# A change to a kernel

A Trainium2 kernel in Tile for eight cores. Each change is traced through the code before it is run; then its result is given, and at the end why.

## The inputs

From the reference program:

~~~python
kernel_name = 'mk_adj_preln_d1_adj_r2_e1ec0a'
_drawn_inputs = setup_float32
def setup_float32(seed: int=0):
    np.random.seed(seed)
    _w = jnp.asarray
    def _rec_inputs():
        import jax
        import jax.numpy as jnp
        _gk = jax.random.key(0)
        x = -0.0002928 + 1 * jax.random.normal(jax.random.fold_in(_gk, 1), (2048, 256), jnp.float32)
        _a = jax.random.bernoulli(jax.random.fold_in(_gk, 2), 0.00390625, (2048, 2048))
        _a = jnp.logical_or(_a, jnp.swapaxes(_a, -1, -2))
        _a = jnp.logical_or(_a, jnp.eye(2048, dtype=bool))
        _af = _a.astype(jnp.float32)
        adj = _af
        return (x, adj)
    x, adj = _rec_inputs()
    def _L0_gnn_setup():
        import jax, jax.numpy as jnp
        import numpy as np
        N = 4096
        D = 256
        L = 2
        NEG_SLOPE = 0.01
        def _gat_layer(x, W, adj):
            proj = x @ W
            Wh, Ws = jnp.split(proj, 2, axis=-1)
            scores = Wh @ Ws.T
            a = jax.nn.softmax(scores, axis=-1) * adj
            out = a @ Wh
            out = out + x
            return jax.nn.leaky_relu(out, NEG_SLOPE)
        key = jax.random.key(0)
        k1, k2, k3 = jax.random.split(key, 3)
        inputs = jax.random.normal(k1, (N, D), dtype=jnp.float32)
        adj = jax.random.randint(k2, (N, N), 0, 2).astype(jnp.float32)
        W_stack = jax.random.normal(k3, (L, D, 2 * D), dtype=jnp.float32) * (1.0 / np.sqrt(D))
        return {'inputs': inputs, 'adj': adj, 'W_stack': W_stack}
    _L0_gnn_all = _L0_gnn_setup()
    _L0_gnn_in = {k: v for k, v in _L0_gnn_all.items() if k in ('W_stack',)}
    del _L0_gnn_all
    return {'x': x, 'adj': adj, 'L0_gnn_W_stack': _L0_gnn_in['W_stack']}
def setup_float32(seed=0):
    import zlib
    import numpy as np
    out = dict(_drawn_inputs(seed))
    spreads = {}
    factors = {}
    for name, (base, spread) in spreads.items():
        noise = np.random.default_rng([zlib.crc32(name.encode()), seed]).standard_normal(out[name].shape)
        drawn = base * np.exp(spread * noise) if base else spread * noise
        out[name] = jnp.asarray(drawn.astype(out[name].dtype))
    for name, factor in factors.items():
        out[name] = (out[name] * factor).astype(out[name].dtype)
    return out
def setup_inputs():
    return {k: jnp.asarray(v).astype(jnp.bfloat16) for k, v in setup_float32(0).items()}
~~~

## The kernel

This version passes the check below.

~~~python
import concourse.bass as bass
from concourse import mybir
from concourse.libnrt import PhysicalAddress
from concourse.masks import make_identity
from concourse.replica_groups import get_dma_mask_from_physical, logical_to_physical_core_id
ALU = mybir.AluOpType
ACTF = mybir.ActivationFunctionType
AX = mybir.AxisListType.X
BF = mybir.dt.bfloat16
F32 = mybir.dt.float32
ET = mybir.EngineType
NC = 8
D = 256
N = 2048
EPS = 1e-5
SLOPE = 0.01
WARM = 7
ORDER = """
st0:V ag0:V ln0:A rs0:A fill@z0 st1:V hp0:V ag1:V ln1:A rs1:A tp00@t0 hn00:V wt0@t1 hts00:V wh0@s0 whT0:A hp1:V
tp01@t0 hts01:V w2T:A wh1@s1 whT1:A g00@s0 vp00@t0 gt00:A vp01@t1 g01@s1 Sa@s0 fill@z1 vs00:V gt01:A vs01:A
Sb@s1 Ma:V Mb:V at00@t0 fill@z1 m00:V Xa:A atc00:V Xb:A at01@t1 atc01:A Ta@t0 Ka:V Sd@s0 r00:V Md:V wt1@t0
Qa@z0 ri00:V dh00:V wTc:A Sc@s1 at10@t1 Mc:V dg00:V atc10:A Tb@t0 m01:V Pa@z1 dl00:V Kb:V Xc:A hn01:V at11@t1
atc11:V D00 Tc@t0 Xd:A Pb Kc:V R0@t1 Td@t0 r01:V dg01:V ri01:V Rs0:A dh01:V u0:V dl01:V apm@t1 Qc@z0 hts10:V
Kd:V Pc@z1 D01 R1@t0 apc:A g10@t1 Pd Rs1:A gt10:V Se@s1 u1:V hts11:V Me:V g11@t0 gt11:A vp10@t1 vs10:V Sf@s0
tn0@t0 Xe:A Mf:V Xf:A Te@t1 Ke:V Sg@s1 vp11@t1 Sh@s0 Mg:V vs11:A m10:V Xg:A Mh:V m11:V Tf@t1 hn10:A Pe@z0 Tg@t0
f11:A Kf:V Pf@z1 Kg:V Xh:A Th@t1 f10:A r10:V za1:V r11:V za0:A ri10:V rj10:V dg10:V Pg@z0 D10 I10 Kh:V rl0:A
tn1@t0 ri11:V Ph@z1 rj11:V ya0:V y0:V dg11:V hn11:A I11 D11 rl1:A ya1:V y1:V
"""
BLOCKS = dict(a=(0, 0, 0), b=(0, 0, 1), c=(0, 1, 0), d=(0, 1, 1),
              e=(1, 0, 0), f=(1, 1, 0), g=(1, 0, 1), h=(1, 1, 1))
def input_shard_spec():
    rows = (("core_a", "core_b", "hbm"), None)
    return {"x": rows, "adj": rows}
def kernel(tc, ins, outs):
    nc = tc.nc
    x, adj, w = ins["x"], ins["adj"], ins["L0_gnn_W_stack"]
    out = outs[0]
    v, act, pe, gp = nc.vector, nc.scalar, nc.tensor, nc.gpsimd
    def after(inst, earlier):
        tc.add_manual_dep(inst.ins, earlier.ins.name,
                          mybir.DependencyInfo(mybir.DependencyClass.Sync, mybir.DependencyReason.DATA),
                          reason="exchange first")
    order = []
    for word in ORDER.split():
        word, _, eng = word.partition(":")
        name, _, slot = word.partition("@")
        order.append((name, slot, eng))
    place = {name: k for k, (name, _, _) in enumerate(order)}
    with (
        tc.sbuf_pool(name="const", bufs=1) as cp,
        tc.psum_pool(name="ps", bufs=1) as pp,
    ):
        def sb(shape, dt, name):
            return cp.tile(shape, dt, name=name)
        ident = sb([128, 128], BF, "ident")
        ones = sb([128, 128], BF, "ones")
        warm = sb([128, 512], BF, "warm")
        epsb = sb([128, 1], F32, "epsb")
        x_sb = [sb([128, D], BF, f"x_sb{t}") for t in range(2)]
        w_sb = [sb([128, 2, 512], BF, f"w_sb{l}") for l in range(2)]
        adj_sb = [sb([128, N], BF, f"adj_sb{i}") for i in range(2)]
        adjT = [[sb([128, 8, 128], BF, f"adjT{i}{p}") for p in range(2)] for i in range(2)]
        hT_send = [[sb([128, 2, 128], BF, f"hTs{l}{t}") for t in range(2)] for l in range(2)]
        hT_all = [[sb([128, 8, 2, 128], BF, f"hTa{l}{t}") for t in range(2)] for l in range(2)]
        v_send = [[sb([128, D], BF, f"vs{l}{t}") for t in range(2)] for l in range(2)]
        v_all = [[sb([128, 8, D], BF, f"va{l}{t}") for t in range(2)] for l in range(2)]
        gT = [[sb([128, 2, 128], BF, f"gT{l}{t}") for t in range(2)] for l in range(2)]
        h_nat = [[sb([128, D], BF, f"h{l}{t}") for t in range(2)] for l in range(2)]
        y_send = [sb([128, D], BF, f"ys{t}") for t in range(2)]
        y_all = [sb([128, NC - 1, D], BF, f"ya{t}") for t in range(2)]
        w2T = sb([128, 2, D], BF, "w2T")
        wT = sb([128, 4, D], BF, "wT")
        a_sb = sb([128, 2, D], BF, "a_sb")
        hp = [sb([128, D], BF, f"hp{t}") for t in range(2)]
        whT = [sb([128, 2, 128], BF, f"whT{t}") for t in range(2)]
        st = [sb([128, 6], F32, f"st{t}") for t in range(2)]
        mv = [sb([128, 2], F32, f"mv{t}") for t in range(2)]
        rs = [sb([128, 1], F32, f"rs{t}") for t in range(2)]
        q = {}
        for l in range(2):
            for i in range(2):
                s = f"{l}{i}"
                q[l, i] = dict(
                    nm=sb([128, 2], F32, "nm" + s), m=sb([128, 1], F32, "m" + s), rr=sb([128, 2], F32, "rr" + s),
                    f=sb([128, 1], F32, "f" + s), rb=sb([128, 1], BF, "rb" + s), ri=sb([128, 1], F32, "ri" + s),
                    rj=sb([128, 1], F32, "rj" + s), dg=sb([128, 128], BF, "dg" + s), dh=sb([128, 128], BF, "dh" + s),
                    dl=sb([128, 128], BF, "dl" + s), R=sb([128, 128], F32, "R" + s), u=sb([128, 2, 128], F32, "u" + s),
                    za=sb([128, D], BF, "za" + s), rl=sb([128, D], F32, "rl" + s), y1=sb([128, D], F32, "y1" + s),
                )
        e_sb = {n: sb([128, 8, 128], BF, "e_" + n) for n in BLOCKS}
        p_sb = {n: sb([128, 8, 128], BF, "p_" + n) for n in BLOCKS}
        shared = [t[:] for l in range(2) for t in hT_all[l] + v_all[l]] + [t[:] for t in y_all]
        wv = w.rearrange("l (k p) e -> p l k e", p=128)
        nc.sync.dma_start(out=x_sb[0][:], in_=x[0:128, :])
        act.dma_start(out=x_sb[1][:], in_=x[128:256, :])
        nc.sync.dma_start(out=w_sb[0][:], in_=wv[:, 0])
        nc.sync.dma_start(out=adj_sb[0][:], in_=adj[0:128, :])
        late = [nc.sync.dma_start(out=w_sb[1][:], in_=wv[:, 1]),
                nc.sync.dma_start(out=adj_sb[1][:], in_=adj[128:256, :])]
        v.memset(warm[:], 0.0)
        v.memset(epsb[:], EPS)
        v.memset(ones[:], 1.0)
        for t in range(2):
            v.memset(y_all[t][:], 0.0)
        make_identity(nc, ident[:])
        act.preload_act_table_set("natural_log_exp_and_others")
        ps = {}
        def pt(slot, shape, dt, name):
            ps[name] = pp.tile(shape, dt, tag=slot, name=name)
            return ps[name]
        def evac(eng, dst, src):
            return act.copy(dst, src) if eng == "A" else v.tensor_copy(dst, src)
        with (
            tc.collective(replica_groups=[list(range(NC))], shared_outs=shared, sems=10) as cc,
            tc.manual_schedule(engines={ET.PE, ET.Activation, ET.DVE}),
        ):
            sems = list(cc.sems)
            def bcast(dst, src, pattern="R p f -> S p R f"):
                s = sems.pop(0)
                inc = cc.remote_dma_broadcast_einops(dst[:], src[:], remote_sem=s, repeat=pattern)
                cc.wait_inc(s, inc, acquire=[dst[:]])
            fills = [0]
            def do_fill(slot, eng):
                fills[0] += 1
                wps = pt(slot, [128, 512], F32, f"wps{fills[0]}")
                for _ in range(WARM if fills[0] == 1 else 1):
                    pe.matmul(wps[:], warm[:, 0:128], warm[:], start=True, stop=True)
            def do_st(slot, eng, t):
                v.bn_stats(st[t][:], x_sb[t][:])
            def do_ag(slot, eng, t):
                v.bn_aggr(mv[t][:], st[t][:])
            def do_ln(slot, eng, t):
                act.activation(rs[t][:], mv[t][:, 1:2], ACTF.Ln, bias=epsb[:])
            def do_rs(slot, eng, t):
                act.activation(rs[t][:], rs[t][:], ACTF.Exp, scale=-0.5)
            def do_hp(slot, eng, t):
                v.tensor_scalar(hp[t][:], x_sb[t][:], mv[t][:, 0:1], rs[t][:], ALU.subtract, ALU.mult)
            def do_tp0(slot, eng, t):
                tp = pt(slot, [128, 2, 128], BF, f"tp{t}")
                for k in range(2):
                    pe.transpose(tp[:, k, :], hp[t][:, k * 128:(k + 1) * 128], ident[:])
            def relu_to(eng, dst, src):
                if eng == "A":
                    act.activation(dst, src, ACTF.Relu)
                else:
                    v.tensor_scalar(dst, src, 0.0, None, ALU.max)
            def do_hts0(slot, eng, t):
                relu_to(eng, hT_send[0][t][:], ps[f"tp{t}"][:])
                bcast(hT_all[0][t], hT_send[0][t], "R p k f -> S p R k f")
            def do_hn0(slot, eng, t):
                relu_to(eng, h_nat[0][t][:], hp[t][:])
            def do_wt0(slot, eng):
                wt = pt(slot, [128, 2, D], BF, "wt0")
                for ec in range(2):
                    for dc in range(2):
                        pe.transpose(wt[:, ec, dc * 128:(dc + 1) * 128],
                                     w_sb[0][:, dc, 256 + ec * 128: 384 + ec * 128], ident[:])
            def do_w2T(slot, eng):
                evac(eng, w2T[:], ps["wt0"][:])
            def do_wh(slot, eng, t):
                wh = pt(slot, [128, 2, 128], F32, f"wh{t}")
                for ec in range(2):
                    for k in range(2):
                        pe.matmul(wh[:, ec, :], w_sb[0][:, k, ec * 128:(ec + 1) * 128],
                                  hT_send[0][t][:, k, :], start=(k == 0), stop=(k == 1))
            def do_whT(slot, eng, t):
                evac(eng, whT[t][:], ps[f"wh{t}"][:])
            def do_g0(slot, eng, t):
                g = pt(slot, [128, 2, 128], F32, f"g0{t}")
                for dc in range(2):
                    for k in range(2):
                        pe.matmul(g[:, dc, :], w2T[:, k, dc * 128:(dc + 1) * 128],
                                  whT[t][:, k, :], start=(k == 0), stop=(k == 1))
            def vp(slot, l, t):
                z = pt(slot, [128, D], F32, f"vp{l}{t}")
                for k in range(2):
                    pe.matmul(z[:], hT_send[l][t][:, k, :], w_sb[l][:, k, 0:256], start=(k == 0), stop=(k == 1))
            def vs(eng, l, t):
                last = evac(eng, v_send[l][t][:], ps[f"vp{l}{t}"][:])
                bcast(v_all[l][t], v_send[l][t])
                if l == 0:
                    for d in late:
                        after(d, last)
            def do_wt1(slot, eng):
                wt = pt(slot, [128, 4, D], BF, "wt1")
                for half in range(2):
                    for ec in range(2):
                        for dc in range(2):
                            pe.transpose(
                                wt[:, half * 2 + ec, dc * 128:(dc + 1) * 128],
                                w_sb[1][:, dc, half * 256 + ec * 128: half * 256 + ec * 128 + 128], ident[:])
            def do_wTc(slot, eng):
                evac(eng, wT[:], ps["wt1"][:])
            def do_apm(slot, eng):
                a = pt(slot, [128, 2, D], F32, "apm")
                for dc in range(2):
                    for ec in range(2):
                        pe.matmul(a[:, dc, :], wT[:, ec, dc * 128:(dc + 1) * 128], wT[:, 2 + ec, :],
                                  start=(ec == 0), stop=(ec == 1))
            def do_apc(slot, eng):
                evac(eng, a_sb[:], ps["apm"][:])
            def do_g1(slot, eng, t):
                g = pt(slot, [128, 2, 128], F32, f"g1{t}")
                for dc in range(2):
                    for k in range(2):
                        pe.matmul(g[:, dc, :], a_sb[:, k, dc * 128:(dc + 1) * 128],
                                  hT_send[1][t][:, k, :], start=(k == 0), stop=(k == 1))
            def gt(eng, l, t):
                evac(eng, gT[l][t][:], ps[f"g{l}{t}"][:])
            def at(slot, i, p):
                adj_v = adj_sb[i][:].rearrange("p (r q j) -> p q r j", r=8, q=2)
                a = pt(slot, [128, 8, 128], BF, f"at{i}{p}")
                for r in range(8):
                    pe.transpose(a[:, r, :], adj_v[:, p, r, :], ident[:])
            def atc(eng, i, p):
                evac(eng, adjT[i][p][:], ps[f"at{i}{p}"][:])
            def do_S(slot, eng, n):
                l, i, p = BLOCKS[n]
                s = pt(slot, [128, 8, 128], F32, f"s_{n}")
                for half in range(2):
                    for k in range(2):
                        pe.matmul(s[:, half * 4:half * 4 + 4, :], gT[l][i][:, k, :],
                                  hT_all[l][p][:, half * 4:half * 4 + 4, k, :],
                                  start=(k == 0), stop=(k == 1))
            def do_M(slot, eng, n):
                l, i, p = BLOCKS[n]
                v.tensor_reduce(q[l, i]["nm"][:, p:p + 1], ps[f"s_{n}"][:].rearrange("p a b -> p (a b)"),
                                AX, ALU.max, negate=True)
            def m(l, i):
                s = q[l, i]
                v.tensor_tensor(s["m"][:], s["nm"][:, 0:1], s["nm"][:, 1:2], ALU.min)
            def do_X(slot, eng, n):
                l, i, p = BLOCKS[n]
                s = q[l, i]
                bias = s["nm"][:, 0:1] if l == 1 and p == 0 else s["m"][:]
                act.activation(e_sb[n][:], ps[f"s_{n}"][:], ACTF.Exp, bias=bias, accum_out=s["rr"][:, p:p + 1])
            def do_T(slot, eng, n):
                t = pt(slot, [128, 8, 128], BF, f"t_{n}")
                for r in range(8):
                    pe.transpose(t[:, r, :], e_sb[n][:, r, :], ident[:])
            def do_K(slot, eng, n):
                l, i, p = BLOCKS[n]
                v.tensor_tensor(p_sb[n][:], ps[f"t_{n}"][:], adjT[i][p][:], ALU.mult)
            def do_Q(slot, eng, n):
                pt(slot, [128, 128], F32, f"z0{BLOCKS[n][1]}0")
            def do_P(slot, eng, n):
                l, i, p = BLOCKS[n]
                if l == 0:
                    if p == 0:
                        pt(slot, [128, 128], F32, f"z0{i}1")
                    last = p == 1 and place[f"P{n}"] > place[f"D0{i}"]
                    for dh in range(2):
                        for r in range(8):
                            pe.matmul(ps[f"z0{i}{dh}"][:], v_all[0][p][:, r, dh * 128:(dh + 1) * 128], p_sb[n][:, r, :],
                                      start=(p == 0 and r == 0), stop=(last and r == 7))
                else:
                    z = pt(slot, [128, D], F32, f"z1{i}{p}")
                    for r in range(8):
                        pe.matmul(z[:], p_sb[n][:, r, :], v_all[1][p][:, r, :], start=(r == 0), stop=(p == 0 and r == 7))
            def r_(l, i):
                s = q[l, i]
                with nc.allow_low_precision("the same rounded sum scales the residual and divides the result"):
                    if l == 0:
                        v.tensor_tensor(s["rb"][:], s["rr"][:, 0:1], s["rr"][:, 1:2], ALU.add)
                    else:
                        v.scalar_tensor_tensor(s["rb"][:], s["rr"][:, 0:1], s["f"][:], s["rr"][:, 1:2],
                                               ALU.mult, ALU.add)
            def ri(l, i):
                v.reciprocal(q[l, i]["ri"][:], q[l, i]["rb"][:])
            def rj(l, i):
                v.tensor_scalar(q[l, i]["rj"][:], q[l, i]["ri"][:], SLOPE, None, ALU.mult)
            def dg(l, i):
                v.tensor_tensor(q[l, i]["dg"][:], ident[:], q[l, i]["rb"][:].to_broadcast([128, 128]), ALU.mult)
            def dh(l, i):
                v.tensor_scalar(q[l, i]["dh"][:], ident[:], q[l, i]["ri"][:], None, ALU.mult)
            def dl(l, i):
                s = q[l, i]
                v.scalar_tensor_tensor(s["dl"][:], ident[:], s["ri"][:], s["dh"][:], ALU.mult, ALU.subtract)
            def do_R(slot, eng, i):
                r = pt(slot, [128, 128], F32, f"R{i}")
                pe.matmul(r[:], ones[:], q[0, i]["dh"][:], start=True, stop=False)
                pe.matmul(r[:], ones[:], q[0, i]["dl"][:], start=False, stop=True)
            def do_Rs(slot, eng, i):
                evac(eng, q[0, i]["R"][:], ps[f"R{i}"][:])
            def D_(l, i):
                s = q[l, i]
                if l == 0:
                    last = place[f"D0{i}"] > place["P" + "bd"[i]]
                    for k in range(2):
                        pe.matmul(ps[f"z0{i}{k}"][:], h_nat[0][i][:, k * 128:(k + 1) * 128], s["dg"][:],
                                  start=False, stop=last)
                else:
                    pe.matmul(ps[f"z1{i}1"][:], s["dg"][:], h_nat[1][i][:], start=False,
                              stop=place[f"D1{i}"] > place[f"I1{i}"])
            def I_(l, i):
                pe.matmul(ps[f"z1{i}1"][:], ident[:], q[1, i]["za"][:], start=False,
                          stop=place[f"I1{i}"] > place[f"D1{i}"])
            def do_u(slot, eng, i):
                s = q[0, i]
                for k in range(2):
                    v.tensor_tensor(s["u"][:, k, :], ps[f"z0{i}{k}"][:], s["R"][:], ALU.mult)
            def do_hts1(slot, eng, i):
                s = q[0, i]
                v.scalar_tensor_tensor(hT_send[1][i][:], s["u"][:], SLOPE, s["u"][:], ALU.mult, ALU.max)
                bcast(hT_all[1][i], hT_send[1][i], "R p k f -> S p R k f")
            def do_tn(slot, eng, i):
                t = pt(slot, [128, 2, 128], BF, f"tn{i}")
                for k in range(2):
                    pe.transpose(t[:, k, :], hT_send[1][i][:, k, :], ident[:])
            def do_hn1(slot, eng, i):
                evac(eng, h_nat[1][i][:], ps[f"tn{i}"][:].rearrange("p a b -> p (a b)"))
            def f_(l, i):
                s = q[l, i]
                act.activation(s["f"][:], s["nm"][:, 0:1], ACTF.Exp, bias=s["m"][:], scale=-1.0)
            def do_za(slot, eng, i):
                s, z = q[1, i], ps[f"z1{i}0"]
                if eng == "A":
                    act.activation(s["za"][:], z[:], ACTF.Copy, scale=s["f"][:])
                else:
                    v.tensor_scalar(s["za"][:], z[:], s["f"][:], None, ALU.mult)
            def do_rl(slot, eng, i):
                act.activation(q[1, i]["rl"][:], ps[f"z1{i}1"][:], ACTF.Relu, scale=q[1, i]["ri"][:])
            def do_ya(slot, eng, i):
                s = q[1, i]
                v.scalar_tensor_tensor(s["y1"][:], ps[f"z1{i}1"][:], s["rj"][:], x_sb[i][:], ALU.mult, ALU.add)
            def do_y(slot, eng, i):
                s = q[1, i]
                v.scalar_tensor_tensor(y_send[i][:], s["rl"][:], 1.0 - SLOPE, s["y1"][:], ALU.mult, ALU.add)
                s = sems.pop(0)
                for arm in tc.SwitchCoreId([ET.Pool]):
                    rank = arm.logical % NC
                    node = arm.node_id_4
                    base = arm.logical - rank
                    phys = [logical_to_physical_core_id(base + r, node) for r in range(NC)]
                    masks = [get_dma_mask_from_physical(phys[r], phys[0]) for r in range(NC)]
                    if rank == 0:
                        cc.wait_inc(s, sum(k.bit_count() for k in masks[1:]), acquire=[y_all[i][:]])
                    else:
                        root = PhysicalAddress.from_phys(phys[0], node)
                        cc.remote_dma(y_all[i][:, rank - 1, :], y_send[i][:], remote_sem=s,
                                      pid=root.pnc, routing_id=root.rid, dma_engine_mask=masks[rank])
                ov = out.rearrange("(r t p) d -> p t r d", r=8, t=2)
                act.dma_start(out=ov[:, i, 0], in_=y_send[i][:])
                nc.sync.dma_start(out=ov[:, i, 1:], in_=y_all[i][:])
            pair = lambda fn: (lambda slot, eng, l, i: fn(l, i))
            steps = dict(
                fill=do_fill, st=do_st, ag=do_ag, ln=do_ln, rs=do_rs, hp=do_hp, tp0=do_tp0, hts0=do_hts0, hn0=do_hn0,
                wt0=do_wt0, w2T=do_w2T, wh=do_wh, whT=do_whT, g0=do_g0, g1=do_g1, wt1=do_wt1, wTc=do_wTc,
                apm=do_apm, apc=do_apc, R=do_R, Rs=do_Rs, u=do_u, hts1=do_hts1, tn=do_tn, hn1=do_hn1, za=do_za,
                rl=do_rl, ya=do_ya, y=do_y,
                vp0=lambda slot, eng, t: vp(slot, 0, t), vp1=lambda slot, eng, t: vp(slot, 1, t),
                vs0=lambda slot, eng, t: vs(eng, 0, t), vs1=lambda slot, eng, t: vs(eng, 1, t),
                gt0=lambda slot, eng, t: gt(eng, 0, t), gt1=lambda slot, eng, t: gt(eng, 1, t),
                at=lambda slot, eng, i, p: at(slot, i, p), atc=lambda slot, eng, i, p: atc(eng, i, p),
                m=pair(m), r=pair(r_), ri=pair(ri), rj=pair(rj), dg=pair(dg), dh=pair(dh), dl=pair(dl),
                D=pair(D_), I=pair(I_), f=pair(f_),
                S=do_S, M=do_M, X=do_X, T=do_T, K=do_K, P=do_P, Q=do_Q,
            )
            for name, slot, eng in order:
                if name in steps:
                    steps[name](slot, eng)
                    continue
                if name[:-1] in steps and name[-1] in BLOCKS:
                    steps[name[:-1]](slot, eng, name[-1])
                    continue
                head = name.rstrip("0123456789")
                digits = name[len(head):]
                for cut in range(len(digits)):
                    fn = steps.get(head + digits[:cut])
                    nargs = len(digits) - cut
                    if fn is not None and fn.__code__.co_argcount == 2 + nargs:
                        break
                else:
                    raise ValueError(name)
                fn(slot, eng, *map(int, digits[cut:]))
~~~

## The check

Each version is built for the chip and then run in the instruction-level simulator with its race detector on. The run must end, and the outputs must be finite and agree with the reference within bounds. A version can fail by a data race, a semaphore race, a deadlock, NaN or inf, wrong values, a read of memory that it has not written, or a refusal by the build. The simulator fills memory that was never written with NaN and refuses most reads of bytes that still belong to an earlier tile. Tile gives a tile its slot at its first write; tiles of one tag take their slots in the order in which the code first writes them, while other ready work may be reordered; a deadlock over slots is found when the kernel is built. The race detector takes semaphore waits and drains, with what follows from them, as order. Queue order serves between TensorE's matmuls and transposes, except in the row-tile case below; on another engine it does not order a compute instruction's write after an earlier compute instruction's read, whatever the distance. It also counts as data races, when nothing orders them, two engines on one PSUM bank and 32-partition quadrant, reads included; two matmuls from different row tiles of one tiling mode into one bank and quadrant; and two Pool instructions in which different Q7 cores both read or both write the same 16 partitions, the cores being counted from each operand's start partition. A wait on an engine's compute instruction covers its earlier compute instructions. Most reads of SBUF or PSUM bytes last written under another tensor's name are refused, padding included.

## Change 1, to the kernel above

~~~diff
--- before.py
+++ after.py
@@ -16,15 +16,19 @@
 SLOPE = 0.01
 WARM = 7
 ORDER = """
-st0:V ag0:V ln0:A rs0:A fill@z0 st1:V hp0:V ag1:V ln1:A rs1:A tp00@t0 hn00:V wt0@t1 hts00:V wh0@s0 whT0:A hp1:V
-tp01@t0 hts01:V w2T:A wh1@s1 whT1:A g00@s0 vp00@t0 gt00:A vp01@t1 g01@s1 Sa@s0 fill@z1 vs00:V gt01:A vs01:A
-Sb@s1 Ma:V Mb:V at00@t0 fill@z1 m00:V Xa:A atc00:V Xb:A at01@t1 atc01:A Ta@t0 Ka:V Sd@s0 r00:V Md:V wt1@t0
-Qa@z0 ri00:V dh00:V wTc:A Sc@s1 at10@t1 Mc:V dg00:V atc10:A Tb@t0 m01:V Pa@z1 dl00:V Kb:V Xc:A hn01:V at11@t1
-atc11:V D00 Tc@t0 Xd:A Pb Kc:V R0@t1 Td@t0 r01:V dg01:V ri01:V Rs0:A dh01:V u0:V dl01:V apm@t1 Qc@z0 hts10:V
-Kd:V Pc@z1 D01 R1@t0 apc:A g10@t1 Pd Rs1:A gt10:V Se@s1 u1:V hts11:V Me:V g11@t0 gt11:A vp10@t1 vs10:V Sf@s0
-tn0@t0 Xe:A Mf:V Xf:A Te@t1 Ke:V Sg@s1 vp11@t1 Sh@s0 Mg:V vs11:A m10:V Xg:A Mh:V m11:V Tf@t1 hn10:A Pe@z0 Tg@t0
-f11:A Kf:V Pf@z1 Kg:V Xh:A Th@t1 f10:A r10:V za1:V r11:V za0:A ri10:V rj10:V dg10:V Pg@z0 D10 I10 Kh:V rl0:A
-tn1@t0 ri11:V Ph@z1 rj11:V ya0:V y0:V dg11:V hn11:A I11 D11 rl1:A ya1:V y1:V
+fill@u4 st0:V fill@u7 ag0:V ln0:A st1:V rs0:A ag1:V ln1:A rs1:A hp0:V tp00@u0 wt0@u1 hts00:V hn00:V w2T:A
+wh0@u2 whT0:A hp1:V tp01@u3 at00@u4 g00@u5 vp00@u6 gt00:A hts01:V vp01@u7 vs01:A wh1@u0 vs00:V whT1:A Aax@u1
+Sax Aay@u2 g01@u3 atc00:V Say Max:V Abx@u5 Aby@u6 May:V gt01:A Sby Mby:V Adx@u7 Sbx Ady@u0 Acx@u4 Mbx:V m00:V
+at01@u3 Sdy Xay:A atc01:V Sdx Mdx:V Acy@u3 Scx Mdy:V Scy Xax:A Qa@u2 Xbx:A Mcx:V Ta@u1 Ka:V wt1@u5 Xby:A r00:V
+Tb@u6 wTc:A Mcy:V m01:V ri00:V Pa@u1 Xcy:A Xcx:A hn01:A at10@u5 Qc@u3 Kb:V dh00:V Pby dl00:V R0@u6 dg00:V
+atc10:V Rs0:A Xdy:A D00y Tc@u4 at11@u6 Xdx:A u0y:V hts10y:V atc11:A Kc:V apm@u5 apc:A Pbx r01:V Td@u1 D00x
+ri01:V dg01:V dh01:V dl01:V u0x:V Pc@u0 D01y R1@u4 Kd:V Pdx hts10x:V D01x g10@u7 Pdy Rs1:V u1x:V hts11x:V
+gt10:A Aex@u6 Sex u1y:V hts11y:V Aey@u5 Sey Mex:V vp11@u2 Mey:V vs11:A mA0:V Xex:A g11@u1 Agx@u4 Agy@u3 Sgy
+tn0@u7 gt11:V Mgy:V Sgx vp10@u0 Mgx:V Afx@u2 Sfx Mfx:V vs10:A Afy@u1 Xey:A Sfy m10:V Ahy@u6 Te@u0 hn10:A Mfy:V
+tn1@u5 Ahx@u7 Ke:V Xgy:A Shx mA1:V Shy Mhx:V Xgx:A Tgy@u3 Tgx@u0 Kgy:V ry0:V Pe@u4 Xfx:A Xfy:A rx0:V Mhy:V
+Kgx:V Tf@u2 f10:A za0:A m11:V r10:V ri10:V dg10:V rx1:V Kf:V rj10:V Pgx@u3 I10x D10x Pgy@u1 ya0x:V D10y Xhx:A
+Thx@u0 I10y yb0x:V Xhy:A ry1:V Khx:V f11:A Thy@u4 hn11:A r11:V Khy:V yb0y:V y0x:V dg11:V Pf@u7 ri11:V za1:A
+ya0y:V Phx@u2 D11x rj11:V I11x y0y:V Phy@u6 I11y yb1x:V ya1x:V y1x:V D11y yb1y:V ya1y:V y1y:V
 """
 BLOCKS = dict(a=(0, 0, 0), b=(0, 0, 1), c=(0, 1, 0), d=(0, 1, 1),
               e=(1, 0, 0), f=(1, 1, 0), g=(1, 0, 1), h=(1, 1, 1))
@@ -61,13 +65,13 @@
         adj_sb = [sb([128, N], BF, f"adj_sb{i}") for i in range(2)]
         adjT = [[sb([128, 8, 128], BF, f"adjT{i}{p}") for p in range(2)] for i in range(2)]
         hT_send = [[sb([128, 2, 128], BF, f"hTs{l}{t}") for t in range(2)] for l in range(2)]
-        hT_all = [[sb([128, 8, 2, 128], BF, f"hTa{l}{t}") for t in range(2)] for l in range(2)]
+        hT_all = [[[sb([128, 8, 128], BF, f"hTa{l}{t}{k}") for k in range(2)] for t in range(2)] for l in range(2)]
         v_send = [[sb([128, D], BF, f"vs{l}{t}") for t in range(2)] for l in range(2)]
         v_all = [[sb([128, 8, D], BF, f"va{l}{t}") for t in range(2)] for l in range(2)]
         gT = [[sb([128, 2, 128], BF, f"gT{l}{t}") for t in range(2)] for l in range(2)]
         h_nat = [[sb([128, D], BF, f"h{l}{t}") for t in range(2)] for l in range(2)]
-        y_send = [sb([128, D], BF, f"ys{t}") for t in range(2)]
-        y_all = [sb([128, NC - 1, D], BF, f"ya{t}") for t in range(2)]
+        y_send = [[sb([128, 128], BF, f"ys{t}{h}") for h in range(2)] for t in range(2)]
+        y_all = [[sb([128, NC - 1, 128], BF, f"ya{t}{h}") for h in range(2)] for t in range(2)]
         w2T = sb([128, 2, D], BF, "w2T")
         wT = sb([128, 4, D], BF, "wT")
         a_sb = sb([128, 2, D], BF, "a_sb")
@@ -81,15 +85,16 @@
             for i in range(2):
                 s = f"{l}{i}"
                 q[l, i] = dict(
-                    nm=sb([128, 2], F32, "nm" + s), m=sb([128, 1], F32, "m" + s), rr=sb([128, 2], F32, "rr" + s),
+                    nm=sb([128, 4], F32, "nm" + s), mA=sb([128, 1], F32, "mA" + s), m=sb([128, 1], F32, "m" + s), rr=sb([128, 4], F32, "rr" + s), rx=sb([128, 1], F32, "rx" + s), ry=sb([128, 1], F32, "ry" + s),
                     f=sb([128, 1], F32, "f" + s), rb=sb([128, 1], BF, "rb" + s), ri=sb([128, 1], F32, "ri" + s),
                     rj=sb([128, 1], F32, "rj" + s), dg=sb([128, 128], BF, "dg" + s), dh=sb([128, 128], BF, "dh" + s),
                     dl=sb([128, 128], BF, "dl" + s), R=sb([128, 128], F32, "R" + s), u=sb([128, 2, 128], F32, "u" + s),
-                    za=sb([128, D], BF, "za" + s), rl=sb([128, D], F32, "rl" + s), y1=sb([128, D], F32, "y1" + s),
+                    za=sb([128, D], BF, "za" + s), ya=sb([128, 2, 128], BF, "ya" + s), yb=sb([128, 2, 128], BF, "yb" + s),
                 )
         e_sb = {n: sb([128, 8, 128], BF, "e_" + n) for n in BLOCKS}
         p_sb = {n: sb([128, 8, 128], BF, "p_" + n) for n in BLOCKS}
-        shared = [t[:] for l in range(2) for t in hT_all[l] + v_all[l]] + [t[:] for t in y_all]
+        shared = [t[:] for l in range(2) for t in hT_all[l][0] + hT_all[l][1] + v_all[l]]
+        shared += [t[:] for t in y_all[0] + y_all[1]]
         wv = w.rearrange("l (k p) e -> p l k e", p=128)
         nc.sync.dma_start(out=x_sb[0][:], in_=x[0:128, :])
         act.dma_start(out=x_sb[1][:], in_=x[128:256, :])
@@ -100,8 +105,6 @@
         v.memset(warm[:], 0.0)
         v.memset(epsb[:], EPS)
         v.memset(ones[:], 1.0)
-        for t in range(2):
-            v.memset(y_all[t][:], 0.0)
         make_identity(nc, ident[:])
         act.preload_act_table_set("natural_log_exp_and_others")
         ps = {}
@@ -111,14 +114,16 @@
         def evac(eng, dst, src):
             return act.copy(dst, src) if eng == "A" else v.tensor_copy(dst, src)
         with (
-            tc.collective(replica_groups=[list(range(NC))], shared_outs=shared, sems=10) as cc,
+            tc.collective(replica_groups=[list(range(NC))], shared_outs=shared, sems=16) as cc,
             tc.manual_schedule(engines={ET.PE, ET.Activation, ET.DVE}),
         ):
             sems = list(cc.sems)
             def bcast(dst, src, pattern="R p f -> S p R f"):
                 s = sems.pop(0)
-                inc = cc.remote_dma_broadcast_einops(dst[:], src[:], remote_sem=s, repeat=pattern)
-                cc.wait_inc(s, inc, acquire=[dst[:]])
+                inc = cc.remote_dma_broadcast_einops(dst, src, remote_sem=s, repeat=pattern)
+                cc.wait_inc(s, inc, acquire=[dst])
+            def send_hT(l, t, k):
+                bcast(hT_all[l][t][k][:], hT_send[l][t][:, k, :])
             fills = [0]
             def do_fill(slot, eng):
                 fills[0] += 1
@@ -146,7 +151,8 @@
                     v.tensor_scalar(dst, src, 0.0, None, ALU.max)
             def do_hts0(slot, eng, t):
                 relu_to(eng, hT_send[0][t][:], ps[f"tp{t}"][:])
-                bcast(hT_all[0][t], hT_send[0][t], "R p k f -> S p R k f")
+                for k in range(2):
+                    send_hT(0, t, k)
             def do_hn0(slot, eng, t):
                 relu_to(eng, h_nat[0][t][:], hp[t][:])
             def do_wt0(slot, eng):
@@ -177,7 +183,7 @@
                     pe.matmul(z[:], hT_send[l][t][:, k, :], w_sb[l][:, k, 0:256], start=(k == 0), stop=(k == 1))
             def vs(eng, l, t):
                 last = evac(eng, v_send[l][t][:], ps[f"vp{l}{t}"][:])
-                bcast(v_all[l][t], v_send[l][t])
+                bcast(v_all[l][t][:], v_send[l][t][:])
                 if l == 0:
                     for d in late:
                         after(d, last)
@@ -214,57 +220,73 @@
                     pe.transpose(a[:, r, :], adj_v[:, p, r, :], ident[:])
             def atc(eng, i, p):
                 evac(eng, adjT[i][p][:], ps[f"at{i}{p}"][:])
-            def do_S(slot, eng, n):
-                l, i, p = BLOCKS[n]
-                s = pt(slot, [128, 8, 128], F32, f"s_{n}")
-                for half in range(2):
-                    for k in range(2):
-                        pe.matmul(s[:, half * 4:half * 4 + 4, :], gT[l][i][:, k, :],
-                                  hT_all[l][p][:, half * 4:half * 4 + 4, k, :],
-                                  start=(k == 0), stop=(k == 1))
-            def do_M(slot, eng, n):
-                l, i, p = BLOCKS[n]
-                v.tensor_reduce(q[l, i]["nm"][:, p:p + 1], ps[f"s_{n}"][:].rearrange("p a b -> p (a b)"),
+            def A(slot, n, h):
+                l, i, p = BLOCKS[n]
+                pe.matmul(pt(slot, [128, 4, 128], F32, f"s_{n}{h}")[:], gT[l][i][:, 0, :],
+                          hT_all[l][p][0][:, 4 * h:4 * h + 4, :], start=True, stop=False)
+            def S(slot, n, h):
+                l, i, p = BLOCKS[n]
+                pe.matmul(ps[f"s_{n}{h}"][:], gT[l][i][:, 1, :],
+                          hT_all[l][p][1][:, 4 * h:4 * h + 4, :], start=False, stop=True)
+            def M(slot, n, h):
+                l, i, p = BLOCKS[n]
+                c = 2 * p + h
+                v.tensor_reduce(q[l, i]["nm"][:, c:c + 1], ps[f"s_{n}{h}"][:].rearrange("p a b -> p (a b)"),
                                 AX, ALU.max, negate=True)
             def m(l, i):
                 s = q[l, i]
-                v.tensor_tensor(s["m"][:], s["nm"][:, 0:1], s["nm"][:, 1:2], ALU.min)
-            def do_X(slot, eng, n):
-                l, i, p = BLOCKS[n]
-                s = q[l, i]
-                bias = s["nm"][:, 0:1] if l == 1 and p == 0 else s["m"][:]
-                act.activation(e_sb[n][:], ps[f"s_{n}"][:], ACTF.Exp, bias=bias, accum_out=s["rr"][:, p:p + 1])
-            def do_T(slot, eng, n):
-                t = pt(slot, [128, 8, 128], BF, f"t_{n}")
-                for r in range(8):
-                    pe.transpose(t[:, r, :], e_sb[n][:, r, :], ident[:])
-            def do_K(slot, eng, n):
-                l, i, p = BLOCKS[n]
-                v.tensor_tensor(p_sb[n][:], ps[f"t_{n}"][:], adjT[i][p][:], ALU.mult)
+                v.tensor_reduce(s["m"][:], s["nm"][:], AX, ALU.min)
+            def do_mA(slot, eng, i):
+                s = q[1, i]
+                v.tensor_tensor(s["mA"][:], s["nm"][:, 0:1], s["nm"][:, 1:2], ALU.min)
+            def X(slot, n, h):
+                l, i, p = BLOCKS[n]
+                s, c = q[l, i], 2 * p + h
+                act.activation(e_sb[n][:, 4 * h:4 * h + 4, :], ps[f"s_{n}{h}"][:], ACTF.Exp,
+                               bias=s["mA" if l == 1 and p == 0 else "m"][:], accum_out=s["rr"][:, c:c + 1])
+            def T(slot, n, lo, hi):
+                t = pt(slot, [128, hi - lo, 128], BF, f"t_{n}{lo}")
+                for r in range(lo, hi):
+                    pe.transpose(t[:, r - lo, :], e_sb[n][:, r, :], ident[:])
+            def K(slot, n, lo, hi):
+                l, i, p = BLOCKS[n]
+                v.tensor_tensor(p_sb[n][:, lo:hi, :], ps[f"t_{n}{lo}"][:], adjT[i][p][:, lo:hi, :], ALU.mult)
             def do_Q(slot, eng, n):
                 pt(slot, [128, 128], F32, f"z0{BLOCKS[n][1]}0")
             def do_P(slot, eng, n):
                 l, i, p = BLOCKS[n]
                 if l == 0:
-                    if p == 0:
-                        pt(slot, [128, 128], F32, f"z0{i}1")
-                    last = p == 1 and place[f"P{n}"] > place[f"D0{i}"]
+                    pt(slot, [128, 128], F32, f"z0{i}1")
                     for dh in range(2):
                         for r in range(8):
                             pe.matmul(ps[f"z0{i}{dh}"][:], v_all[0][p][:, r, dh * 128:(dh + 1) * 128], p_sb[n][:, r, :],
-                                      start=(p == 0 and r == 0), stop=(last and r == 7))
+                                      start=(r == 0), stop=False)
                 else:
-                    z = pt(slot, [128, D], F32, f"z1{i}{p}")
+                    z = pt(slot, [128, D], F32, f"z1{i}")
                     for r in range(8):
-                        pe.matmul(z[:], p_sb[n][:, r, :], v_all[1][p][:, r, :], start=(r == 0), stop=(p == 0 and r == 7))
+                        pe.matmul(z[:], p_sb[n][:, r, :], v_all[1][p][:, r, :], start=(r == 0), stop=(r == 7))
+            def PH(slot, n, h):
+                l, i, p = BLOCKS[n]
+                if l == 0:
+                    last = place[f"P{n}{'xy'[h]}"] > place[f"D0{i}{'xy'[h]}"]
+                    for r in range(8):
+                        pe.matmul(ps[f"z0{i}{h}"][:], v_all[0][p][:, r, h * 128:(h + 1) * 128], p_sb[n][:, r, :],
+                                  start=False, stop=(last and r == 7))
+                    return
+                z = pt(slot, [128, 128], F32, f"y{i}{h}")
+                for r in range(8):
+                    pe.matmul(z[:], p_sb[n][:, r, :], v_all[1][p][:, r, h * 128:(h + 1) * 128], start=(r == 0), stop=False)
             def r_(l, i):
                 s = q[l, i]
                 with nc.allow_low_precision("the same rounded sum scales the residual and divides the result"):
                     if l == 0:
-                        v.tensor_tensor(s["rb"][:], s["rr"][:, 0:1], s["rr"][:, 1:2], ALU.add)
+                        v.tensor_reduce(s["rb"][:], s["rr"][:], AX, ALU.add)
                     else:
-                        v.scalar_tensor_tensor(s["rb"][:], s["rr"][:, 0:1], s["f"][:], s["rr"][:, 1:2],
-                                               ALU.mult, ALU.add)
+                        v.scalar_tensor_tensor(s["rb"][:], s["rx"][:], s["f"][:], s["ry"][:], ALU.mult, ALU.add)
+            def do_rx(slot, eng, i):
+                v.tensor_tensor(q[1, i]["rx"][:], q[1, i]["rr"][:, 0:1], q[1, i]["rr"][:, 1:2], ALU.add)
+            def do_ry(slot, eng, i):
+                v.tensor_tensor(q[1, i]["ry"][:], q[1, i]["rr"][:, 2:3], q[1, i]["rr"][:, 3:4], ALU.add)
             def ri(l, i):
                 v.reciprocal(q[l, i]["ri"][:], q[l, i]["rb"][:])
             def rj(l, i):
@@ -282,27 +304,22 @@
                 pe.matmul(r[:], ones[:], q[0, i]["dl"][:], start=False, stop=True)
             def do_Rs(slot, eng, i):
                 evac(eng, q[0, i]["R"][:], ps[f"R{i}"][:])
-            def D_(l, i):
-                s = q[l, i]
-                if l == 0:
-                    last = place[f"D0{i}"] > place["P" + "bd"[i]]
-                    for k in range(2):
-                        pe.matmul(ps[f"z0{i}{k}"][:], h_nat[0][i][:, k * 128:(k + 1) * 128], s["dg"][:],
-                                  start=False, stop=last)
-                else:
-                    pe.matmul(ps[f"z1{i}1"][:], s["dg"][:], h_nat[1][i][:], start=False,
-                              stop=place[f"D1{i}"] > place[f"I1{i}"])
-            def I_(l, i):
-                pe.matmul(ps[f"z1{i}1"][:], ident[:], q[1, i]["za"][:], start=False,
-                          stop=place[f"I1{i}"] > place[f"D1{i}"])
-            def do_u(slot, eng, i):
+            def D0(slot, i, h):
+                pe.matmul(ps[f"z0{i}{h}"][:], h_nat[0][i][:, h * 128:(h + 1) * 128], q[0, i]["dg"][:], start=False,
+                          stop=place[f"D0{i}{'xy'[h]}"] > place[f"P{'bd'[i]}{'xy'[h]}"])
+            def D1(slot, i, h):
+                pe.matmul(ps[f"y{i}{h}"][:], q[1, i]["dg"][:], h_nat[1][i][:, h * 128:(h + 1) * 128], start=False,
+                          stop=place[f"D1{i}{'xy'[h]}"] > place[f"I1{i}{'xy'[h]}"])
+            def I1(slot, i, h):
+                pe.matmul(ps[f"y{i}{h}"][:], ident[:], q[1, i]["za"][:, h * 128:(h + 1) * 128], start=False,
+                          stop=place[f"I1{i}{'xy'[h]}"] > place[f"D1{i}{'xy'[h]}"])
+            def U(slot, i, h):
                 s = q[0, i]
-                for k in range(2):
-                    v.tensor_tensor(s["u"][:, k, :], ps[f"z0{i}{k}"][:], s["R"][:], ALU.mult)
-            def do_hts1(slot, eng, i):
-                s = q[0, i]
-                v.scalar_tensor_tensor(hT_send[1][i][:], s["u"][:], SLOPE, s["u"][:], ALU.mult, ALU.max)
-                bcast(hT_all[1][i], hT_send[1][i], "R p k f -> S p R k f")
+                v.tensor_tensor(s["u"][:, h, :], ps[f"z0{i}{h}"][:], s["R"][:], ALU.mult)
+            def HT(slot, i, h):
+                u = q[0, i]["u"][:, h, :]
+                v.scalar_tensor_tensor(hT_send[1][i][:, h, :], u, SLOPE, u, ALU.mult, ALU.max)
+                send_hT(1, i, h)
             def do_tn(slot, eng, i):
                 t = pt(slot, [128, 2, 128], BF, f"tn{i}")
                 for k in range(2):
@@ -311,65 +328,71 @@
                 evac(eng, h_nat[1][i][:], ps[f"tn{i}"][:].rearrange("p a b -> p (a b)"))
             def f_(l, i):
                 s = q[l, i]
-                act.activation(s["f"][:], s["nm"][:, 0:1], ACTF.Exp, bias=s["m"][:], scale=-1.0)
+                act.activation(s["f"][:], s["mA"][:], ACTF.Exp, bias=s["m"][:], scale=-1.0)
             def do_za(slot, eng, i):
-                s, z = q[1, i], ps[f"z1{i}0"]
+                s, z = q[1, i], ps[f"z1{i}"]
                 if eng == "A":
                     act.activation(s["za"][:], z[:], ACTF.Copy, scale=s["f"][:])
                 else:
                     v.tensor_scalar(s["za"][:], z[:], s["f"][:], None, ALU.mult)
-            def do_rl(slot, eng, i):
-                act.activation(q[1, i]["rl"][:], ps[f"z1{i}1"][:], ACTF.Relu, scale=q[1, i]["ri"][:])
-            def do_ya(slot, eng, i):
-                s = q[1, i]
-                v.scalar_tensor_tensor(s["y1"][:], ps[f"z1{i}1"][:], s["rj"][:], x_sb[i][:], ALU.mult, ALU.add)
-            def do_y(slot, eng, i):
-                s = q[1, i]
-                v.scalar_tensor_tensor(y_send[i][:], s["rl"][:], 1.0 - SLOPE, s["y1"][:], ALU.mult, ALU.add)
+            def YA(slot, i, h):
+                v.scalar_tensor_tensor(q[1, i]["ya"][:, h], ps[f"y{i}{h}"][:], q[1, i]["ri"][:],
+                                       x_sb[i][:, h * 128:(h + 1) * 128], ALU.mult, ALU.add)
+            def YB(slot, i, h):
+                v.scalar_tensor_tensor(q[1, i]["yb"][:, h], ps[f"y{i}{h}"][:], q[1, i]["rj"][:],
+                                       x_sb[i][:, h * 128:(h + 1) * 128], ALU.mult, ALU.add)
+            def Y(slot, i, h):
+                v.tensor_tensor(y_send[i][h][:], q[1, i]["ya"][:, h], q[1, i]["yb"][:, h], ALU.max)
                 s = sems.pop(0)
-                for arm in tc.SwitchCoreId([ET.Pool]):
+                ov = out.rearrange("(r t p) (h d) -> p t h r d", r=8, t=2, h=2)[:, i, h]
+                for arm in tc.SwitchCoreId([ET.Pool, ET.SP]):
                     rank = arm.logical % NC
                     node = arm.node_id_4
                     base = arm.logical - rank
                     phys = [logical_to_physical_core_id(base + r, node) for r in range(NC)]
                     masks = [get_dma_mask_from_physical(phys[r], phys[0]) for r in range(NC)]
                     if rank == 0:
-                        cc.wait_inc(s, sum(k.bit_count() for k in masks[1:]), acquire=[y_all[i][:]])
+                        cc.wait_inc(s, sum(k.bit_count() for k in masks[1:]), acquire=[y_all[i][h][:]])
+                        nc.sync.dma_start(out=ov[:, 0], in_=y_send[i][h][:])
+                        nc.sync.dma_start(out=ov[:, 1:], in_=y_all[i][h][:])
                     else:
                         root = PhysicalAddress.from_phys(phys[0], node)
-                        cc.remote_dma(y_all[i][:, rank - 1, :], y_send[i][:], remote_sem=s,
+                        cc.remote_dma(y_all[i][h][:, rank - 1, :], y_send[i][h][:], remote_sem=s,
                                       pid=root.pnc, routing_id=root.rid, dma_engine_mask=masks[rank])
-                ov = out.rearrange("(r t p) d -> p t r d", r=8, t=2)
-                act.dma_start(out=ov[:, i, 0], in_=y_send[i][:])
-                nc.sync.dma_start(out=ov[:, i, 1:], in_=y_all[i][:])
             pair = lambda fn: (lambda slot, eng, l, i: fn(l, i))
             steps = dict(
                 fill=do_fill, st=do_st, ag=do_ag, ln=do_ln, rs=do_rs, hp=do_hp, tp0=do_tp0, hts0=do_hts0, hn0=do_hn0,
                 wt0=do_wt0, w2T=do_w2T, wh=do_wh, whT=do_whT, g0=do_g0, g1=do_g1, wt1=do_wt1, wTc=do_wTc,
-                apm=do_apm, apc=do_apc, R=do_R, Rs=do_Rs, u=do_u, hts1=do_hts1, tn=do_tn, hn1=do_hn1, za=do_za,
-                rl=do_rl, ya=do_ya, y=do_y,
+                apm=do_apm, apc=do_apc, R=do_R, Rs=do_Rs, tn=do_tn, hn1=do_hn1, za=do_za,
+                mA=do_mA, rx=do_rx, ry=do_ry,
                 vp0=lambda slot, eng, t: vp(slot, 0, t), vp1=lambda slot, eng, t: vp(slot, 1, t),
                 vs0=lambda slot, eng, t: vs(eng, 0, t), vs1=lambda slot, eng, t: vs(eng, 1, t),
                 gt0=lambda slot, eng, t: gt(eng, 0, t), gt1=lambda slot, eng, t: gt(eng, 1, t),
                 at=lambda slot, eng, i, p: at(slot, i, p), atc=lambda slot, eng, i, p: atc(eng, i, p),
-                m=pair(m), r=pair(r_), ri=pair(ri), rj=pair(rj), dg=pair(dg), dh=pair(dh), dl=pair(dl),
-                D=pair(D_), I=pair(I_), f=pair(f_),
-                S=do_S, M=do_M, X=do_X, T=do_T, K=do_K, P=do_P, Q=do_Q,
+                m=pair(m), r=pair(r_), ri=pair(ri), rj=pair(rj), dg=pair(dg), dh=pair(dh), dl=pair(dl), f=pair(f_),
             )
-            for name, slot, eng in order:
+            block_steps = dict(Q=do_Q, P=do_P, T=lambda slot, eng, n: T(slot, n, 0, 8), K=lambda slot, eng, n: K(slot, n, 0, 8))
+            half_steps = dict(
+                A=A, S=S, M=M, X=X, P=PH,
+                T=lambda slot, n, h: T(slot, n, 4 * h, 4 * h + 4), K=lambda slot, n, h: K(slot, n, 4 * h, 4 * h + 4))
+            row_half_steps = dict(D0=D0, u=U, hts1=HT, D1=D1, I1=I1, ya=YA, yb=YB, y=Y)
+            def run(name, slot, eng):
                 if name in steps:
-                    steps[name](slot, eng)
-                    continue
-                if name[:-1] in steps and name[-1] in BLOCKS:
-                    steps[name[:-1]](slot, eng, name[-1])
-                    continue
+                    return steps[name](slot, eng)
+                half = "xy".find(name[-1])
+                if half >= 0:
+                    body = name[:-1]
+                    if body[-1] in BLOCKS:
+                        return half_steps[body[:-1]](slot, body[-1], half)
+                    return row_half_steps[body[:-1]](slot, int(body[-1]), half)
+                if name[-1] in BLOCKS:
+                    return block_steps[name[:-1]](slot, eng, name[-1])
                 head = name.rstrip("0123456789")
                 digits = name[len(head):]
                 for cut in range(len(digits)):
                     fn = steps.get(head + digits[:cut])
-                    nargs = len(digits) - cut
-                    if fn is not None and fn.__code__.co_argcount == 2 + nargs:
-                        break
-                else:
-                    raise ValueError(name)
-                fn(slot, eng, *map(int, digits[cut:]))
+                    if fn is not None and fn.__code__.co_argcount == 2 + len(digits) - cut:
+                        return fn(slot, eng, *map(int, digits[cut:]))
+                raise ValueError(name)
+            for name, slot, eng in order:
+                run(name, slot, eng)
~~~

### Trace

1. Inventory in diff order.
 - ORDER: PSUM tags t0/t1/s0/s1/z0/z1 become u0..u7, and the score, mask and product steps split into halves x/y.
 - `hT_all`: one [128,8,128] tile per k, names `hTa{l}{t}{k}`.
 - `y_send`, `y_all`: split by half h, names `ys{t}{h}` and `ya{t}{h}`.
 - `q`: `nm` and `rr` grow to 4 columns; `mA`, `rx`, `ry`, `ya`, `yb` are added; `rl`, `y1` are removed. The new names are `"ya" + s` and the like.
 - `shared`: lists the new halves. The memsets of `y_all` are removed.
 - `sems` goes from 10 to 16; `bcast` takes APs; `send_hT` is added.
 - A/S/M/X/T/K/P/D/I/U/HT work per half.
 - The output is YA, YB and Y, with the output DMAs inside rank 0's arm on SP.
 - The dispatcher is rewritten as `run`.

2. Semaphores. `hT` takes 2·2·2 = 8, `v_all` takes 4, and Y takes 2·2 = 4. The sum 16 equals `sems=16`, so the last `sems.pop(0)` still finds one, and each serves one destination.

3. PSUM space. Eight tags with one buffer each. Among the largest tiles are `[128, 4, 128]` F32 = 2048 B, `t_` `[128, 8, 128]` BF = 2048 B, `wt1` 4·256·2 = 2048 B and `apm` 2·256·4 = 2048 B. Eight banks hold them exactly.

4. Do the PSUM tags turn over in a possible order?
 - First trips, u1: `wt0` is read by w2T before `Aax@u1`; `s_a0` is read by Xax before `Ta@u1`; `t_a0` is read by Ka before `Pa@u1` writes `z001`.
 - Middle, u1: `z001` ends at u0y, before `Td@u1`. On u2, Qa names `z000` after Xay has read `s_a1`; `z000` ends at u0x, before `vp11@u2`. On u3, `z010` ends at u1x, before `Agy@u3`; on u0, `z011` ends at u1y, before `vp10@u0`.
 - Last: `Thy@u4` follows za0, the reader of `z10`; `Pf@u7` follows Xhx; `Phx@u2` follows Kf; `Phy@u6` follows Xhy.
 Every predecessor's last reader stands earlier in ORDER, so these tags bring no cycle.

5. Accumulation. A uses `start=True`, S uses `start=False` on the same bank, and no other tile shares it. P at l=0 starts both `z0{i}` banks from different tiles. D00y follows Pby and is last; Pdy follows D01y and is last. For layer 1, PH starts `y{i}{h}` and D1 and I1 add to it. The Trainium skill says a start clears the `has_written` bits of a whole bank across the written quadrants; each of these groups has its bank alone, so no partial sum is lost.

6. Statistics. Max, May, Mby and Mbx precede m00; Mdx, Mdy, Mcx and Mcy precede m01. m10 follows Mex, Mey, Mgy, Mgx; m11 follows Mfx, Mfy, Mhy, Mhx. mA0 follows Mex and Mey, and mA1 follows Mfx and Mfy. r00 reads four `rr` columns after Xay, Xax, Xbx, Xby; r10 follows rx0, ry0 and f10. No column is read before it is written.

7. Algebra and operands. `max(z*ri + x, z*rj + x)` with rj = 0.01·ri is leaky_relu(z·ri) + x, equal to the old form. YA, YB, K and U each take one PSUM tensor and SBUF for the rest, within the one-PSUM-input limit that the Trainium skill states for VectorE. The bf16 reduce into `rb` is under `allow_low_precision`.

8. Parsing. `hts10y` gives `row_half_steps["hts1"]` with i=0; `D00y` gives `D0`, 0; `Sax` gives `half_steps["S"]`, a; `rx0` ends in a digit and reaches `do_rx`. None reaches the ValueError.

9. Does removing `v.memset(y_all[t][:], 0.0)` leave an unwritten read? Formerly every rank ran the output DMA. Now only rank 0 reads `y_all`, after `cc.wait_inc(..., acquire=[y_all[i][h][:]])`, and ranks 1 to 7 fill all seven rows. The other ranks leave `out` unwritten. In the old code they wrote zeros into seven parts of eight, so only rank 0's output could have agreed with the reference. That read closes.

10. Do the new SBUF names stay distinct? `sb` calls `cp.tile(shape, dt, name=name)` in a pool with `bufs=1` and no explicit tag, so the name is what keeps the tiles apart: a default tag is the tile's name, and equal tags share the slots. `y_all` takes `f"ya{t}{h}"`: ya00, ya01, ya10, ya11. The dict takes `"ya" + s` with s = `f"{l}{i}"`: ya00, ya01, ya10, ya11. All four coincide. The old names were `ya0`, `ya1` and `y1`+s, `rl`+s, with no clash.

11. Effect. For ya00 and ya01 the dict's layer-0 tile is never written, so it needs no slot. For ya10, `y_all[1][0]` (7·128·2 = 1792 B) and `q[1,0]["ya"]` (512 B) are both used with one slot; ya11 is the same with `y_all[1][1]` and `q[1,1]["ya"]`.

12. Which holds the slot first? `y_all[1][0][:]` is in `shared_outs` at the entry of `tc.collective`, where peers need its address and permission to write. Taken as the first claim, it comes before ORDER runs. Its last access is `nc.sync.dma_start(out=ov[:, 1:], in_=y_all[i][h][:])` in y1x. `q[1,0]["ya"]` is first written at ya0x, far earlier on DVE, and must await that release. y1x itself needs `y_send[1][0]` from a DVE instruction that the manual schedule puts after ya0x. So ya0x waits for y1x and y1x stands behind ya0x: a cycle.

13. Could the claim come later, at y1x? Then `q[1,0]["ya"]` would be read last at y0y, before y1x, and the slots could turn over. How `shared_outs` registers its claim is not printed. Since `hT_all` too has no local write before its remote writes, the claim at entry is the more natural reading. For ya11 a late claim turns over as well: y1x reads `q[1,1]["ya"]`'s x half, and the claim at y1y follows the read in `Y`.

14. Weighing. PSUM order, semaphores, values and reads close. What remains is the doubled names ya10 and ya11 in a one-buffer pool, where a tile held from collective entry to the last output blocks the writes of ya0x and ya1x. The forecast is a deadlock over slots found at the build; the uncertainty is whether a repeated name really shares a slot and when the shared outputs claim theirs.

Verdict before the run: it deadlocks (chance of passing: 27 in 100).

### Result

The version deadlocked.

~~~text
concourse.bass_interp.DeadlockException: Deadlock detected!
Tile ya10_215 (needed by I-737, InstTensorScalarPtr from kernel.py::339) is waiting for a slot of tag 'ya10' (without tag= or offset=, a tile's tag is its name) of pool 'const' (bufs=1); all of that tag's slots are held by ya10_148.
If the tiles on a line above must be live at the same time, raise bufs= for their tag or give some of them another tag.
Core 0, ins I-746, InstTensorScalarPtr from kernel.py::342 deadlocked waiting for instruction I-737, InstTensorScalarPtr from kernel.py::339 to start in instruction I-746
Core 0, ins I-748, InstTensorTensor from kernel.py::289 deadlocked waiting for instruction I-746, InstTensorScalarPtr from kernel.py::342 to start in instruction I-748
Core 0, ins I-749, InstTensorTensor from kernel.py::253 deadlocked waiting for instruction I-748, InstTensorTensor from kernel.py::289 to start in instruction I-749
Core 0, ins I-757, InstTensorScalarPtr from kernel.py::285 deadlocked waiting for instruction I-748, InstTensorTensor from kernel.py::289 to complete in instruction I-757
Core 0, ins I-757, InstTensorScalarPtr from kernel.py::285 deadlocked waiting for instruction I-749, InstTensorTensor from kernel.py::253 to start in instruction I-757
Core 0, ins I-758, InstTensorTensor from kernel.py::253 deadlocked waiting for instruction I-757, InstTensorScalarPtr from kernel.py::285 to start in instruction I-758
Core 0, ins I-759, InstTensorScalarPtr from kernel.py::342 deadlocked waiting for instruction I-758, InstTensorTensor from kernel.py::253 to start in instruction I-759
Core 0, ins I-760, InstTensorTensor from kernel.py::345 deadlocked waiting for instruction I-746, InstTensorScalarPtr from kernel.py::342 to complete in instruction I-760
Core 0, ins I-760, InstTensorTensor from kernel.py::345 deadlocked waiting for instruction I-737, InstTensorScalarPtr from kernel.py::339 to complete in instruction I-760
Core 0, ins I-760, InstTensorTensor from kernels/til
~~~

## Trying a fix

Steps 10 to 12 found this: ya10_148 is `y_all[1][0]`, and ya10_215, needed by I-737 at line 339, is `q[1, 0]["ya"]` in ya0x. Renaming the tiles of the dict separates all four pairs, ya11 included, and leaves the shared outputs alone.

~~~diff
--- before.py
+++ after.py
@@ -90,5 +90,5 @@
                     rj=sb([128, 1], F32, "rj" + s), dg=sb([128, 128], BF, "dg" + s), dh=sb([128, 128], BF, "dh" + s),
                     dl=sb([128, 128], BF, "dl" + s), R=sb([128, 128], F32, "R" + s), u=sb([128, 2, 128], F32, "u" + s),
-                    za=sb([128, D], BF, "za" + s), ya=sb([128, 2, 128], BF, "ya" + s), yb=sb([128, 2, 128], BF, "yb" + s),
+                    za=sb([128, D], BF, "za" + s), ya=sb([128, 2, 128], BF, "yp" + s), yb=sb([128, 2, 128], BF, "yb" + s),
                 )
         e_sb = {n: sb([128, 8, 128], BF, "e_" + n) for n in BLOCKS}
~~~

The names yp00 to yp11 occur nowhere else, so ya0x and ya1x find free slots while `y_all` keeps its own. The new slots take at most 4 x 512 = 2048 B per partition. The eight PSUM tags turn over in ORDER and the 16 semaphores suffice. The risk left is a hidden fault in the output DMAs inside the arm for rank 0 or in the dropped memsets, which weighs little. Chance of passing: 86 in 100.

The patched version passed the check.

The run confirms that separate names let the build and the check go through; the patched version was not run on a chip. The patch cures the fault: each scratch tile has its own slot, with no order added and no part of the change given up, for at most 2048 bytes more per partition. Other names in the `y_all` line would have served too. The run does not test the `ya10` and `ya11` pairs apart.

## Why change 1 failed

The rule stands in the message: "without tag= or offset=, a tile's tag is its name". The helper `sb` passes only `name=`, and pool `const` has `bufs=1`, so two tiles may carry one name only if their lives can follow each other. Before the change the collected outputs were `ya0` and `ya1`, and no scratch tile had those names.

On a chip. The build stops while the instructions are being ordered, so no program exists and nothing reaches a chip.

The trace in hindsight. Step 10 decided it, with the clash of names in a one-buffer pool, and step 12 holds in the cycle that it draws. Two doubts of steps 13 and 14 are settled: a repeated name does share a slot, and the shared output holds it before the scratch tile's first write rather than from `y1x` on. Step 12's account of why the claim comes at collective entry was a guess about unprinted lines; the message shows the holder, not the moment. Step 11's `ya11` clash is real by the names, though the message shows only `ya10`; the patched version has neither.

To carry over. When a change adds or renames tiles in a one-buffer pool where the name serves as the tag, expand every formatted name over its loops and compare them all, above all those of shared collective outputs: the one here held its slot before the scratch tile's first write. An equal name is a fault only where the tiles cannot take turns in the slot.
